# A change to a kernel

A Trainium2 kernel in raw Bass. Each change is traced through the code before it is run; then its result is given, and at the end why.

## The kernel

This version passes the check below. Parts that the changes do not touch are left out, as marked.

~~~python
from contextlib import ExitStack, contextmanager
from dataclasses import dataclass
import numpy as np
import concourse.bass as bass
from concourse import mybir
F32 = mybir.dt.float32
F32R = mybir.dt.float32r
BF16 = mybir.dt.bfloat16
ALU = mybir.AluOpType
ACT = mybir.ActivationFunctionType
AX = mybir.AxisListType
B, T, E = 2, 1024, 256
P = 128
NT = B * T // P
TB = T // P
KE = E // P
TOK = B * T
HQ, HKV, D = 32, 8, 8
G = HQ // HKV
BIG = -1.0e30
HALF = 512
# ... lines 22 to 24 left out
    before = nc.snapshot_sems()
# ... lines 26 to 58 left out
def keep_busy(nc, ps, ident, bank, count):
    for _ in range(count):
        nc.tensor.matmul(ps[:, bank, 0:P], ident[:], ident[:], start=True, stop=True)
def fetch_unit(sp, cst, dram, n, arrived, what):
    b, kv, p = n // HKV, n % HKV, n % len(cst["q"])
    for part, (first, count) in enumerate(Q_RUNS):
# ... lines 65 to 72 left out
def load_and_project(nc, ps, x_tok, xT, cst, dram, w, later):
    with phase(nc) as ctx:
        sb = lambda n, s, d=F32: ctx.enter_context(nc.sbuf_tensor(n, s, d))
        sem = lambda n: nc.alloc_semaphore(n)
# ... lines 77 to 86 left out
        RING, DEPTH = 3, 4
        rot = sb("p_rot", [P, RING, HALF])
        rest = sb("p_rest", [P, RING, HALF])
        parts = sb("p_parts", [P, DEPTH, 3, HALF], BF16)
        ident, v_aug = cst["ident"], cst["v_aug"]
# ... lines 92 to 105 left out
        def _(sp):
# ... lines 107 to 122 left out
            for m, (kind, c, n) in enumerate(jobs):
                sp.wait_ge(low, m + 1)
                cols = slice(n * HALF, (n + 1) * HALF)
                for s in range(3):
                    if kind == "q":
                        dst = dram["q"][s * D:(s + 1) * D, c * HQ // 2:(c + 1) * HQ // 2, cols].rearrange("d h t -> h d t")
                    else:
                        dst = dram["k"][s, :, cols]
# ... lines 131 to 210 left out
        def _(dve):
# ... lines 212 to 215 left out
            def split(m):
# ... lines 217 to 291 left out
    for half in range(2):
# ... lines 293 to 298 left out
def attention(nc, ctx, ps, x_tok, yT, cst, dram, ow, w):
    sb = lambda n, s, d=F32: ctx.enter_context(nc.sbuf_tensor(f"a_{n}", s, d))
    two = lambda n, s, d=F32: [sb(f"{n}{p}", s, d) for p in range(2)]
    TILES, BANKS = score_tiles(), weight_banks()
# ... lines 303 to 309 left out
    ident, step, hidden, v_aug = (cst[n] for n in ("ident", "step", "hidden", "v_aug"))
# ... lines 311 to 326 left out
    S1, ST, O = 0, 4, 7
    QK_IN, ROW_IN, MOVED = 16 * 4 * len(Q_RUNS), 16 * 3, 16 * G
    PLACE = {}
    flat = lambda v: v.rearrange("p a b -> p (a b)")
    class Engine:
# ... lines 332 to 344 left out
        def walk(self, name, do):
            order = [(t[0], t.split(".")[1], [int(i) for i in t.split(".")[2:]]) for t in ATT_ORDER[name].split()]
            age = {"A": 0, "B": 1, "C": 2, "D": 3, "E": 4}
            for stage in range(UNITS + 4):
                for part, step, args in order:
                    if 0 <= stage - age[part] < UNITS:
                        do[step](stage - age[part], *args)
    inc = lambda ins, name: ins.then_inc(SEM[name][0], 1)
    def scale(pool, n):
        if n % 4 == 3:
            b, half = n // HKV, n % HKV // 4
# ... lines 356 to 365 left out
    def sync(sp):
        E_ = Engine(sp)
        W = E_.wait
# ... lines 369 to 374 left out
        def rows(n):
# ... lines 376 to 385 left out
        def y_load(n):
            if n % 4 == 3:
# ... lines 388 to 390 left out
                b, half = n // HKV, n % HKV // 4
# ... lines 392 to 406 left out
    def gpsimd(pool):
        E_ = Engine(pool)
        W = E_.wait
# ... lines 410 to 414 left out
        def hide(n, x):
            half, j, g, heads, off, y = BANKS[x]
# ... lines 417 to 426 left out
            inc(nc.gpsimd.tensor_tensor(nrest[:, 0, :], nmT[:], nparts[:, 0, :], ALU.subtract), "rest")
# ... lines 428 to 435 left out
    def tensor(pe):
        E_ = Engine(pe)
        W = E_.wait
# ... lines 439 to 461 left out
            inc(nc.tensor.transpose(ps[0:G * TB, bank, 0:P], mx[n % 2][:, 0].rearrange("p g i -> p (g i)"), ident[:]), "turned")
        def weights(n, x):
            half, j, g, heads, off, _ = BANKS[x]
# ... lines 465 to 471 left out
        def values(n, y):
            half, j, off = [(bk[0], bk[1], bk[4]) for bk in BANKS if bk[5] == y][0]
# ... lines 474 to 489 left out
    def scalar(act):
        E_ = Engine(act)
        W = E_.wait
        def exponentials(n, x):
            half, j, g, heads, off, y = BANKS[x]
# ... lines 495 to 506 left out
    def vector(dve):
        E_ = Engine(dve)
        W = E_.wait
# ... lines 510 to 518 left out
        def both(n):
# ... lines 520 to 533 left out
class Norm:
    def __init__(self, nc, ctx, name, x_tok, cst, scaled=True):
        sb = lambda n, s, d=F32: ctx.enter_context(nc.sbuf_tensor(f"{name}_{n}", s, d))
        sem = lambda n: nc.alloc_semaphore(f"{name}_{n}")
# ... lines 538 to 541 left out
        self.stats, self.eps_in, self.rstd, self.done = sem("stats"), sem("eps_in"), sem("rstd"), sem("normed")
# ... lines 543 to 554 left out
    def statistics(self, dve, n, summed=None):
# ... lines 556 to 558 left out
        if n >= 1:
            dve.wait_ge(self.stats, n)
# ... lines 561 to 567 left out
        ins.then_inc(self.stats, 1)
    def inverse_root(self, pool, n):
        nc = self.nc
        pool.wait_ge(self.stats, n + 1)
        nc.gpsimd.tensor_scalar(self.rs[:, n % 2, 0], self.mv[:, n % 2, :, 1], EPS, None, ALU.add).then_inc(self.eps_in, 1)
# ... lines 573 to 584 left out
class Weights:
    def __init__(self, nc, ctx, w):
        sb = lambda n, s, d=F32: ctx.enter_context(nc.sbuf_tensor(f"g_{n}", s, d))
        self.w, self.n_up = w, w["up"].shape[0]
        self.arrived, self.count = ctx.enter_context(nc.semaphore("g_w_in")), 16 * (self.n_up + 5)
# ... lines 590 to 594 left out
    def fetch(self, sp):
# ... lines 596 to 600 left out
        for dst, src in loads:
            sp.dma_start(dst, src).then_inc(self.arrived, 16)
def pair_view(ps, bank):
    return ps[:, bank:bank + 2, :].rearrange("p b (h c) -> p (b h) c", c=E)
# ... lines 605 to 611 stand in the diff
W1 = P + 1
def delta_inputs(g):
    w = np.stack([g["L1_attn_" + n].reshape(KE, P, H, DK) for n in ("Wk", "Wq", "Wv", "Wg")])
    conv = np.stack([g[f"L1_attn_conv_{n}_w"].reshape(H, DK, 4) for n in "kqv"])
    bias = np.stack([g[f"L1_attn_conv_{n}_b"].reshape(H, DK) for n in "kqv"])
# ... lines 617 to 632 stand in the diff
        sb = lambda n, d: ctx.enter_context(nc.sbuf_tensor(n, [P, KE, 4, DK], d))
        self.w, self.raw = w, sb("d_wr", F32)
        self.high, self.low = ([sb(f"d_{n}{p}", F32R) for p in range(2)] for n in ("wh", "wl"))
        self.arrived, self.split = sems.enter_context(nc.semaphore("d_wr_in")), sems.enter_context(nc.semaphore("d_w_split"))
    def fetch(self, sp, h=0):
        sp.dma_start(self.raw[:].rearrange("p k i d -> p (k i d)"), self.w[h].rearrange("p k i d -> p (k i d)")).then_inc(self.arrived, 16)
    def halve(self, nc, pool, h):
        pool.wait_ge(self.arrived, 16 * (h + 1))
        nc.gpsimd.tensor_copy(self.high[h % 2][:], self.raw[:]).then_inc(self.split, 1)
        pool.wait_ge(self.split, 2 * h + 1)
        nc.gpsimd.tensor_tensor(self.low[h % 2][:], self.raw[:], self.high[h % 2][:].bitcast(F32), ALU.subtract).then_inc(self.split, 1)
class OutWeights:
    def __init__(self, nc, ctx, w):
        self.w = w
        self.wo, self.bo = ctx.enter_context(nc.sbuf_tensor("o_wo", [P, KE, E], F32)), ctx.enter_context(nc.sbuf_tensor("o_bo", [P, E], F32))
        self.arrived, self.biased = ctx.enter_context(nc.semaphore("o_w_in")), ctx.enter_context(nc.semaphore("o_biased"))
    def fetch(self, sp):
        sp.dma_start(self.wo[:], self.w["wo"].rearrange("(k p) n -> p k n", p=P)).then_inc(self.arrived, 16)
        sp.dma_start(self.bo[:], self.w["bo"].partition_broadcast(P)).then_inc(self.arrived, 16)
    def add_bias(self, nc, pool, x_tok):
        pool.wait_ge(self.arrived, 32)
        nc.gpsimd.tensor_tensor(x_tok[:], x_tok[:], self.bo[:].unsqueeze(1).to_broadcast([P, NT, E]), ALU.add).then_inc(self.biased, 1)
def middle(nc, ctx, memory, ps, x_tok, yT, xp, z, cst, ow, w, hw, scaled, reciprocal, scale):
    NU = w.n_up
    sb = lambda n, s, d=F32: memory.enter_context(nc.sbuf_tensor(f"m_{n}", s, d))
    sem = lambda n: nc.alloc_semaphore(f"m_{n}")
# ... lines 659 to 666 left out
    turned, uped, act_done = sem("turned"), sem("uped"), sem("act_done")
# ... lines 668 to 674 left out
    ident = cst["ident"]
# ... lines 676 to 681 left out
    cols = lambda n: slice(n * HALF, (n + 1) * HALF)
    def sync(sp):
        pass
    def tensor(pe):
# ... lines 686 to 696 left out
        def turn(n):
            pe.wait_ge(o_norm.done, n + 1)
            for k in range(KE):
# ... lines 700 to 703 left out
                last.then_inc(turned, 1)
# ... lines 705 to 792 left out
    def scalar(act):
        def high_x(n):
            for k in range(KE):
                act.wait_ge(turned, KE * n + k + 1)
                nc.scalar.activation(xp[:, 0, k, cols(n)], ps[:, k, :], ACT.Copy).then_inc(x_high, 1)
# ... lines 798 to 864 left out
    def vector(dve):
        def low_x(n):
            for k in range(KE):
                dve.wait_ge(x_high, KE * n + k + 1)
                nc.vector.tensor_tensor(xp[:, 1, k, cols(n)], ps[:, k, :], plain(xp[:, 0, k, cols(n)]), ALU.subtract).then_inc(x_low, 1)
        def low(m):
            n, c = m // NC, m % NC
            if m % 2 == 0:
                dve.wait_ge(h_high, m + 1)
                nc.vector.tensor_tensor(hp[:, n % 2, 1, c, :], h[:, m % DEEP], plain(hp[:, n % 2, 0, c, :]), ALU.subtract).then_inc(h_low[0], 1)
# ... lines 875 to 880 left out
        def whole_out(n):
            for k in range(KE):
# ... lines 883 to 885 left out
                nc.vector.tensor_copy(yT[:, k, cols(n)], ps[:, k, :]).then_inc(out_whole, 1)
# ... lines 887 to 894 left out
        for n in range(BLK):
            for c in range(NC):
# ... lines 897 to 900 left out
                nc.vector.scalar_tensor_tensor(h[:, m % DEEP], ps[:, UP + 2 * (m % 2) + 1, :], w.up_scale[:, 1, c:c + 1],
                                               h1[:, m % 2], ALU.mult, ALU.mult).then_inc(h_ready, 1)
# ... lines 903 to 939 left out
        nc.vector.tensor_tensor(z[:], ps[:, LOGITS, :].rearrange("p (n h) -> p n h", h=2 * H),
                                bab[:].unsqueeze(1).to_broadcast([P, NT, 2 * H]), ALU.add).then_inc(zs, 1)
    return Programs(sync, gpsimd, tensor, scalar, vector), zs
def delta_scalars(nc, ctx, ps, z, sc, cst, alpha_rows, g_rows, zs):
    sb = lambda n, s, d=F32: ctx.enter_context(nc.sbuf_tensor(f"e_{n}", s, d))
    sem = lambda n: nc.alloc_semaphore(f"e_{n}")
# ... lines 946 to 955 left out
    ident, upto, above, below = cst["ident"], cst["upto"], cst["above"], cst["below"]
# ... lines 957 to 966 left out
    def tensor(pe):
        pe.wait_ge(al_made, B)
        for j in range(2):
            nc.tensor.transpose(ps[:, 3, j * P:(j + 1) * P], al[:, j * P:(j + 1) * P], ident[:]).then_inc(al_turned, 1)
        pe.wait_ge(las, B)
        pe.wait_ge(ones_made, 1)
        flat = la[:].rearrange("p u c -> p (u c)")
        for n, m in ((1, upto), (0, above), (2, below), (3, ones)):
            nc.tensor.matmul(ps[:, 4 + n, 0:HUNITS * TB], m[:], flat, start=True, stop=True).then_inc(sums, 1)
            if n == 0:
                pe.wait_ge(decays, 1)
                for j in range(2):
                    nc.tensor.transpose(ps[:, 2, j * P:(j + 1) * P], gl[:, 1, j * P:(j + 1) * P], ident[:]).then_inc(g_turned, 1)
        keep_busy(nc, ps, ident, 0, 12)
    def scalar(act):
        nc.scalar.preload_act_table(ACT.Exp)
        act.wait_ge(mags, 1)
        nc.scalar.activation(em[:], mag[:], ACT.Exp, scale=-1.0).then_inc(exps, 1)
        for i in range(2):
            nc.scalar.activation(eb[:, i], z[:, :, i * H:(i + 1) * H], ACT.Exp, scale=-1.0).then_inc(exps, 1)
# ... lines 987 to 993 left out
    def vector(dve):
# ... lines 995 to 1004 left out
        nc.vector.scalar_tensor_tensor(mag[:], z[:, :, 0:H], -1.0, z[:, :, 0:H], ALU.mult, ALU.max).then_inc(mags, 1)
# ... lines 1006 to 1010 left out
        for b in range(B):
            nc.vector.scalar_tensor_tensor(lau[:, b], by_batch(z[:, :, 0:H])[:, b], 0.0, by_batch(ln1[:])[:, b],
                                           ALU.min, ALU.subtract).then_inc(las, 1)
# ... lines 1014 to 1016 left out
        for j in range(2):
            dve.wait_ge(g_turned, 2)
            nc.vector.tensor_scalar(gT[:, j, :], ps[:, 2, j * P:(j + 1) * P], KK, None, ALU.mult).then_inc(g_out, 1)
# ... lines 1020 to 1024 left out
        u = lambda t: t.rearrange("p (u c) -> p u c", c=TB)
        link(nc.vector.tensor_scalar(sc[:, :, S_NGEX, :], u(gl[:, 0]), -KK, None, ALU.mult))
        link(nc.vector.scalar_tensor_tensor(sc[:, :, S_BGC, :], u(gl[:, 2]), 1.0 / KK, sc[:, :, S_BETA, :], ALU.mult, ALU.mult))
        link(nc.vector.tensor_copy(sc[:, :, S_GC, :], u(gl[:, 3])))
# ... lines 1029 to 1051 stand in the diff
    two = lambda n, s, d=F32: [sb(f"{n}{p}", s, d) for p in range(2)]
    SEM = {}
    def sem(name, count, start=0):
        SEM[name] = (nc.alloc_semaphore("d_" + name), count, start)
    ident = cst["ident"]
    shapes = {"kq": [P, TB, 2, P], "gate": [P, T], "ap": [P, TB, 2, P], "tt": [P, TB, P], "ktok": [P, TB, P], "vtok": [P, TB, P]}
    kq, gate, ap, tt, ktok, vtok = ([None, None] for _ in range(6))
    kq[0] = sb("kq0", shapes["kq"])
    acc = [sb(f"acc{i}", [P, T]) for i in range(3)]
    gb = sb("gb", [P, TB, P])
    ap[0], tt[0], gate[0] = sb("ap0", shapes["ap"]), sb("tt0", shapes["tt"]), sb("gate0", shapes["gate"])
    abc, dec = sb("abc", [P, TB, W1]), sb("dec", [P, TB, W1])
# ... lines 1064 to 1078 stand in the diff
    o_sb = two("o_sb", [P, TB, P])
    o_g = two("o_g", [P, T])
    og_h, og_l = sb("og_h", [P, T], F32R), sb("og_l", [P, T], F32R)
    st6, mv = sb("st6", [P, 2, TB, 6]), sb("mv", [P, TB, 2])
    eps, zero, ve, rs, mr, nm = (sb(n, [P, TB]) for n in ("eps", "zero", "ve", "rs", "mr", "nm"))
    c_in, c_made = nc.alloc_semaphore("d_c_in"), nc.alloc_semaphore("d_c_made")
    bank_made, ln_made = nc.alloc_semaphore("d_bank_made"), nc.alloc_semaphore("d_ln_made")
    par_in = [nc.alloc_semaphore(f"d_par_in{p}") for p in range(2)]
# ... lines 1087 to 1106 stand in the diff
    flat = lambda t: t.rearrange("p c t -> p (c t)")
    NQ = P // QB
    BANK = {}
    class Engine:
# ... lines 1111 to 1116 left out
        def walk(self, name, do):
            order = [(t[0], t.split(".")[1], [int(i) for i in t.split(".")[2:]]) for t in ORDER[name].split()]
            age = {"E": 0, "L": 1, "S": 2, "O": 3, "X": 4}
            for stage in range(HUNITS + 4):
                for part, step, args in order:
                    if 0 <= stage - age[part] < HUNITS:
                        if stage == HUNITS + 3:
                            ahead[name](self.eng, (step, *args))
                        do[step](stage - age[part], *args)
    inc = lambda ins, name: ins.then_inc(SEM[name][0], 1)
# ... lines 1127 to 1129 left out
    def sync(sp):
        E_ = Engine(sp)
        W = E_.wait
        def fetch_par(h):
            sp.dma_start(par[h % 2][:], a["dpar"][h]).then_inc(par_in[h % 2], 16)
        def fetch_wo(h):
            sp.dma_start(wo[:], a["wo1"].rearrange("(h p) n -> h p n", p=P)[h]).then_inc(wo_in, 16)
        def fetch_alpha(u):
            sp.dma_start(abc[:, :, 1:], alpha_rows[u * TB:(u + 1) * TB, :].partition_broadcast(P)).then_inc(al_in, 16)
        def fetch_g(u):
            sp.dma_start(gb[:], g_rows[u * TB:(u + 1) * TB, :].partition_broadcast(P)).then_inc(gb_in, 16)
# ... lines 1141 to 1147 stand in the diff
        hw.fetch(sp, 1)
        for n in range(HUNITS - 1):
            W("dec", n, 1)
# ... lines 1151 to 1164 left out
    def gpsimd(pool):
        E_ = Engine(pool)
        W = E_.wait
# ... lines 1168 to 1172 left out
            inc(nc.gpsimd.tensor_copy(ss[p][:], sc[:, n]), "ss")
# ... lines 1174 to 1178 left out
        def split(n):
# ... lines 1180 to 1184 left out
        def wo_(n):
# ... lines 1186 to 1191 left out
            nc.gpsimd.tensor_copy(wo_h[g % 2][:], wo[:]).then_inc(wo_split, 1)
            pool.wait_ge(wo_split, 2 * g + 1)
            nc.gpsimd.tensor_tensor(wo_l[g % 2][:], wo[:], wo_h[g % 2][:].bitcast(F32), ALU.subtract).then_inc(wo_split, 1)
        def og(n, j):
# ... lines 1196 to 1198 left out
            inc(nc.gpsimd.tensor_tensor(og_l[:, c], o_g[n % 2][:, c], og_h[:, c].bitcast(F32), ALU.subtract), "og_l")
        def qg(n):
            pool.wait_ge(gb_in, 16 * (n + 1))
# ... lines 1202 to 1222 stand in the diff
            inc(nc.gpsimd.tensor_tensor(ve[:], mv[:, :, 1], eps[:], ALU.add), "ve")
            W("ve", n, 1)
            inc(nc.gpsimd.tensor_tensor(rs[:], ve[:], cst["pow_half"][:, 0:TB], ALU.pow), "rs")
            W("rs", n, 1)
            inc(nc.gpsimd.tensor_tensor(mr[:], mv[:, :, 0], rs[:], ALU.mult), "mr")
            W("mr", n, 1)
            inc(nc.gpsimd.tensor_tensor(nm[:], zero[:], mr[:], ALU.subtract), "nm")
        nc.gpsimd.memset(abc[:, :, 0:1], 0.0).then_inc(c_made, 1)
        nc.gpsimd.memset(dec[:, :, 0:1], 0.0).then_inc(c_made, 1)
# ... lines 1232 to 1241 stand in the diff
        pe.sem_inc(SEM["pw"][0], 2 * TB)
        pe.sem_inc(SEM["o_turned"][0], 4)
        pe.sem_inc(SEM["outp"][0], 8)
        def ring(n, step, reader):
            i = len(E_.ring)
# ... lines 1247 to 1257 left out
        def proj(n, i, h, k):
# ... lines 1259 to 1270 left out
        def gate_(n, h, k):
# ... lines 1272 to 1276 left out
        def pair(n, m):
# ... lines 1278 to 1284 left out
        def k_turn(n, j):
# ... lines 1286 to 1290 left out
        def v_turn(n, j):
            bank = ring(n, ("v_turn", j), ("v_tok", n, j + 1))
            W("silu", n, 3)
            for c in range(4):
                last = nc.tensor.transpose(ps[:, bank, c * P:(c + 1) * P], acc[2][:, (4 * j + c) * P:(4 * j + c + 1) * P], ident[:])
            inc(last, "v_turned")
        def packed(n, lhs, rhs):
# ... lines 1298 to 1332 stand in the diff
                for s in (0, 64):
                    last = nc.tensor.matmul(one_of(n, slice(s + QB, s + 64))[:, c, :], ap[n % 2][s:s + QB, c, 0, s + QB:s + 64],
                                            tp[n % 2][s:s + QB, c, :], start=True, stop=True)
            inc(last, "y")
        def z64(n):
# ... lines 1338 to 1346 stand in the diff
            W("off64", n, 3)
            W("diag", n, 6)
            for c in range(TB):
                last = nc.tensor.matmul(pairs_of(n, (LOWER, UPPER)[c % 2])[:, c // 2, :], ap[n % 2][0:64, c, 0, 64:P], tn[:, c, :], start=True, stop=True)
            inc(last, "y2")
        def z128(n):
# ... lines 1353 to 1357 left out
        def ks(n, c):
            W("state", n, c)
            inc(nc.tensor.matmul(ps[:, KS, 0:P], kq[n % 2][:, c, 0, :], state[:], start=True, stop=True), "ks")
        def qs(n, c):
# ... lines 1362 to 1381 left out
        def pw(n, c):
# ... lines 1383 to 1385 left out
            inc(nc.tensor.matmul(ps[:, QS, 0:P], ap[n % 2][:, c, 1, :], w_sb[:], start=(c == 0), stop=True), "pw")
        def o_turn(n, j):
# ... lines 1388 to 1392 left out
        def out(n, q):
# ... lines 1394 to 1397 left out
            W("og_l", n, q // 2 + 1)
            for t in range(2):
                c = slice((2 * q + t) * P, (2 * q + t + 1) * P)
# ... lines 1401 to 1407 stand in the diff
        W = E_.wait
        act.sem_inc(SEM["o"][0], 1)
        act.sem_inc(SEM["normed"][0], 2)
        act.sem_inc(SEM["og_h"][0], 2)
        def tap(n, i, h):
# ... lines 1413 to 1421 left out
            inc(nc.scalar.activation(acc[i][:, h * HALF:(h + 1) * HALF], ps[:, PROJ + h, :], ACT.Identity, bias=par[p][:, 12 + i:13 + i],
                                     scale=par[p][:, 4 * i + 3:4 * i + 4]), "tap")
        def gate_(n, h):
# ... lines 1425 to 1427 left out
        def silu(n, i):
# ... lines 1429 to 1431 left out
            if i == 2:
                dst, src = acc[i][:], acc[i][:]
            else:
                dst, src = kq[n % 2][:, :, i, :], acc[i][:].rearrange("p (c t) -> p c t", t=P)
            inc(nc.scalar.activation(dst, src, ACT.Silu), "silu")
        def v_turn(n, j):
            W("v_turned", n, j + 1)
            W("pw", n - 2, TB)
            inc(nc.scalar.activation(vtok[n % 2][:, 4 * j:4 * j + 4, :].rearrange("p c d -> p (c d)"), ps[:, BANK[n, "v_turn", j], :], ACT.Copy), "v_tok")
# ... lines 1441 to 1465 stand in the diff
                W("y2", n - 1, 1)
            for q in range(2):
                r = slice(q * QB, (q + 1) * QB)
                inc(nc.scalar.activation(tn[r, :, r], tp[n % 2][r], ACT.Copy), "diag")
            for q in range(NQ):
                r = slice(q * QB, (q + 1) * QB)
                inc(nc.scalar.activation(tt[n % 2][r, :, r], ttp[n % 2][r], ACT.Copy), "diag")
        def z64(n):
# ... lines 1474 to 1478 left out
        def z128(n):
# ... lines 1480 to 1485 left out
        def pw(n, c):
# ... lines 1487 to 1490 left out
        def norm(n, j):
# ... lines 1492 to 1495 left out
        def o_turn(n, j):
# ... lines 1497 to 1500 left out
            inc(nc.scalar.activation(o_g[n % 2][:, j * HALF:(j + 1) * HALF], ps[:, BANK[n, "o_turn", j], :], ACT.Identity, bias=ln2[:, 1:2],
                                     scale=ln2[:, 0:1]), "affine")
        def og(n, j):
            c = slice(j * HALF, (j + 1) * HALF)
            W("gated", n, j + 1)
# ... lines 1506 to 1512 stand in the diff
        W = E_.wait
        dve.sem_inc(SEM["gated"][0], 4)
        dve.sem_inc(SEM["added"][0], 8)
        nc.vector.memset(ps[:, INV:INV + 2, 0:TB * QB], 0.0).then_inc(bank_made, 1)
        taps = ps[:, PROJ:PROJ + 2, :].rearrange("p a b -> p (a b)")
        def conv(n, i, m):
            d, j, p = m + 1, 2 - m, n // 2 % 2
            if m == 0:
                W("tap", n, 2 * i + 2)
            else:
                W("conv", n, 3 * i + m)
            inc(nc.vector.scalar_tensor_tensor(acc[i][:, d:T], taps[:, 0:T - d], par[p][:, 4 * i + j:4 * i + j + 1],
# ... lines 1525 to 1531 stand in the diff
            inc(nc.vector.tensor_tensor_scan(flat(dec), flat(abc), flat(dec), 0.0, ALU.mult, ALU.add), "dec")
        def pair(n, m):
            W("pair", n, m + 1)
            if m == 0:
                W("dec", n, 1)
            d = dec[:, 2 * m:2 * m + 2, 0:P]
            both = bass.AP(d.tensor, d.offset, [[TB * W1, P], [W1, 2], [1, 2], [1, P]])
            inc(nc.vector.tensor_tensor(ap[n % 2][:, 2 * m:2 * m + 2], ps[:, BANK[n, "pair", m], :].rearrange("p (c i t) -> p c i t", c=2, i=2), both,
                                        ALU.mult), "ap")
        def k_turn(n, j):
            W("k_turned", n, j + 1)
# ... lines 1543 to 1567 stand in the diff
                                               ALU.mult, ALU.add), "r")
        def s_(n, c):
            W("s", n, c + 1)
            if c == 0:
                ins = nc.vector.tensor_copy(state[:], ps[:, KS, 0:P])
# ... lines 1573 to 1575 left out
        def pw(n, c):
            W("o", n, c + 1)
            inc(nc.vector.bn_stats(st6[:, n % 2, c, :], o_sb[n % 2][:, c, :]), "stats")
        def stats(n):
# ... lines 1580 to 1584 left out
        def o_turn(n, j):
            W("affine", n, j + 1)
            c = slice(j * HALF, (j + 1) * HALF)
            inc(nc.vector.scalar_tensor_tensor(o_g[n % 2][:, c], gate[n % 2][:, c], 1.0, o_g[n % 2][:, c], ALU.add, ALU.mult), "gated")
        def out(n, q):
            t = n % 2 * TB + 2 * q
            xs = x_tok[:, t:t + 2, :]
# ... lines 1592 to 1598 stand in the diff
    DEPTH = 4
    sb = lambda n, s, d=F32: memory.enter_context(nc.sbuf_tensor(f"l_{n}", s, d))
    sem = lambda n: nc.alloc_semaphore(f"l_{n}")
# ... lines 1602 to 1606 left out
    sb("rest", [P, (4 * 2 * KE * TOK - used) // 4])
# ... lines 1608 to 1615 left out
    turned, uped = sem("turned"), sem("uped")
# ... lines 1617 to 1620 left out
    ident = cst["ident"]
# ... lines 1622 to 1625 left out
    def sync(sp):
        waits(sp, "silu", 3)
        waits(sp, "v_turned", 2)
        waits(sp, "qg", 1)
# ... lines 1630 to 1632 left out
        waits(sp, "gproj", 2)
# ... lines 1634 to 1640 left out
    def turn(pe, n):
        pe.wait_ge(w_norm.done, n + 1)
        if n == 0:
            waits(pe, "conv", 9)
        for k in range(KE):
# ... lines 1646 to 1649 left out
            last.then_inc(turned, 1)
# ... lines 1651 to 1716 left out
    def high_x(act, n):
        for k in range(KE):
            act.wait_ge(turned, KE * n + k + 1)
            if n >= 2:
                act.wait_ge(uped, NC * (n - 1))
            nc.scalar.activation(xp[:, n % 2, 0, k, :], ps[:, k, :], ACT.Copy).then_inc(x_high, 1)
    def scalar(act):
        def high(m):
# ... lines 1725 to 1730 left out
            nc.scalar.activation(hp[n % 2][:, 0, c, :], h[:, m % DEPTH], ACT.Copy).then_inc(h_high, 1)
        act.wait_ge(scale_in, 48)
        for n in range(BLK):
            for c in range(NC):
# ... lines 1735 to 1738 left out
                nc.scalar.activation(h[:, m % DEPTH], ps[:, up_bank(m), :], ACT.Relu, scale=up_scale[:, c:c + 1]).then_inc(h_ready, 1)
# ... lines 1740 to 1754 left out
    def gpsimd(pool):
        def low(m):
            n, c = m // NC, m % NC
            pool.wait_ge(h_high, m + 1)
            nc.gpsimd.tensor_tensor(hp[n % 2][:, 1, c, :], h[:, m % DEPTH], plain(hp[n % 2][:, 0, c, :]), ALU.subtract).then_inc(h_low[1], 1)
# ... lines 1760 to 1827 left out
    return Programs(sync, gpsimd, tensor, scalar, vector), {"PE": ahead_tensor, "ACT": ahead_scalar, "POOL": ahead_gpsimd, "DVE": ahead_vector}
def constants():
    rows, cols = np.arange(P)[:, None], np.arange(P)[None, :]
# ... lines 1831 to 1843 left out
def build(nc, a, out):
    ctx = ExitStack()
    with ctx:
        sb = lambda n, s, d=F32: ctx.enter_context(nc.sbuf_tensor(n, s, d))
        ps = ctx.enter_context(nc.psum_tensor("ps", [P, 8, HALF], F32))
        x_tok = sb("x_tok", [P, NT, E])
        cst = {"ident": sb("ident", [P, P]), "pow_half": sb("pow_half", [P, 8])}
# ... lines 1851 to 1855 left out
        cst["in"], cst["in_n"] = ctx.enter_context(nc.semaphore("c_in")), 80
        cst["first_in"] = ctx.enter_context(nc.semaphore("a_qk_in0"))
# ... lines 1858 to 1861 left out
        for name in ("above", "upto", "below"):
            cst[name] = first_ffn.enter_context(nc.sbuf_tensor(name, [P, P], F32))
# ... lines 1864 to 1870 left out
        for name, shape, kind in (("step", [P, P + P // 2], BF16), ("hidden", [P, 2, P], BF16),
                                  ("step_in", [P, P + P // 2], F32), ("hidden_in", [P, 2, P], F32)):
            cst[name] = layer.enter_context(nc.sbuf_tensor(name, shape, kind))
        cst["v_aug"] = layer.enter_context(nc.sbuf_tensor("v_aug", [P, NT, HKV, VW], F32))
        for name, shape in (("q", [P, 2, T]), ("k", [P, T])):
            cst[name] = [layer.enter_context(nc.sbuf_tensor(f"{name}_{p}", shape, BF16)) for p in range(4)]
# ... lines 1877 to 1925 left out
~~~

## The check

Each version is built for the chip and then run in the instruction-level simulator with its race detector on. The run must end, and the outputs must be finite and agree with the reference within bounds. A version can fail by a data race, a semaphore race, a deadlock, NaN or inf, wrong values, a read of memory that it has not written, or a refusal by the build. The simulator fills memory that was never written with NaN and refuses most reads of bytes that still belong to an earlier tile.

## Change 1, to the kernel above

~~~diff
--- before.py
+++ after.py
@@ -605,7 +605,7 @@
 H, DK = 16, 128
 HUNITS = B * H
 QB = 32
-SMALL = 8
+HB, WAYS, STEPS = QB // 2, 4, 3
 S_BETA, S_NGEX, S_BGC, S_GC = range(4)
 NS = 4
 KK = 1.0 / DK
@@ -617,16 +617,16 @@
     par = np.concatenate([conv.transpose(1, 2, 0, 3).reshape(H, DK, 12), bias.transpose(1, 2, 0),
                           np.zeros((H, DK, 1), np.float32)], 2)
     rows, cols = np.arange(P)[:, None], np.arange(P)[None, :]
-    r, c = np.arange(P)[:, None] % QB, np.arange(QB)[None, :]
-    small = r // SMALL == c // SMALL
-    minus = [-(small & (c > r)).astype(np.float32), -(~small & (c > r)).astype(np.float32)]
+    half = np.arange(P) % QB // HB
+    column = WAYS * np.arange(HB // WAYS)[None, :] + np.arange(P)[:, None] % WAYS
+    unit = np.broadcast_to((column[:, :, None, None] == np.arange(HB)).astype(np.float32), (P, HB // WAYS, 2, HB))
     return {
         "dw": w.transpose(3, 2, 1, 0, 4), "dpar": par, "wab": np.concatenate([g["L1_attn_Wa"], g["L1_attn_Wb"]], 1),
         "bab": np.concatenate([g["L1_attn_ba"], g["L1_attn_bb"]]), "ln": np.stack([g["L1_attn_ln_w"], g["L1_attn_ln_b"]], 1),
         "wo1": g["L1_attn_Wo"],
         "c_below": (rows > cols).astype(np.float32),
-        "c_minus": np.stack(minus, 1),
-        "c_eye": (r == c).astype(np.float32),
+        "c_half": np.stack([half == 0, half == 1, -1.0 * half], 1).astype(np.float32),
+        "c_unit": unit,
     }
 class HeadWeights:
     def __init__(self, nc, ctx, w, sems):
@@ -1029,23 +1029,23 @@
     return Programs(sync, gpsimd, tensor, scalar, vector)
 ORDER = {
     "PE": """
-        O.gate.1.1  O.ks.5 O.pw.4 S.qd.1 S.v_turn.0 O.w.5 X.o_turn.1  S.oc.1 O.qs.5 O.pw.5 O.s.5 L.proj.1.0.0 L.proj.1.0.1
+        O.gate.1.1  O.ks.5 O.pw.4 S.y32 S.v_turn.0 O.w.5 X.o_turn.1  S.z32 O.qs.5 O.pw.5 O.s.5 L.proj.1.0.0 L.proj.1.0.1
         O.ks.6 S.y64 S.k_turn.0 O.w.6 L.proj.1.1.0 L.proj.1.1.1 O.qs.6 O.s.6 O.pw.6 S.z64 O.ks.7 S.v_turn.1 X.out.0 O.w.7 S.y128 O.qs.7 O.pw.7
         S.k_turn.1 S.z128 L.proj.2.0.0 L.proj.2.0.1 L.proj.2.1.0 S.w.0 L.pair.0 S.s.0 L.pair.1 L.proj.2.1.1 S.ks.1 L.pair.2 L.pair.3 S.pw.0 S.w.1
-        S.gate.0.0 S.qs.1 S.s.1 S.gate.0.1 S.pw.1 S.ks.2 X.out.1 X.out.2 S.qs.2 S.w.2  L.sq.0 S.s.2 S.pw.2 E.proj.0.0.0 E.proj.0.0.1
-         E.proj.0.1.0 S.ks.3 L.qd.0  S.w.3 X.out.3 E.proj.0.1.1 S.qs.3 S.s.3 S.pw.3 L.oc.0  S.ks.4 S.gate.1.0 O.o_turn.0
-        S.w.4 S.qs.4 L.sq.1 S.s.4""",
+        S.gate.0.0 S.qs.1 S.s.1 S.gate.0.1 S.pw.1 S.ks.2 X.out.1 X.out.2 S.qs.2 S.w.2 S.s.2 S.pw.2 E.proj.0.0.0 E.proj.0.0.1
+         E.proj.0.1.0 S.ks.3 S.w.3 X.out.3 E.proj.0.1.1 S.qs.3 S.s.3 S.pw.3 S.ks.4 S.gate.1.0 O.o_turn.0
+        S.w.4 S.qs.4 S.s.4""",
     "ACT": """
         O.z64 O.v_turn.1 X.pw.6 X.w.7 O.y128 S.silu.0 X.pw.7 O.z128 S.silu.1 S.tap.2.0 O.w.0 S.tap.2.1 O.pw.0 O.w.1 S.blocks O.gate.0 O.pw.1 O.w.2
-         S.sq.0 X.norm.0 X.norm.1 O.pw.2 L.tap.0.0 O.w.3 L.tap.0.1 S.silu.2 O.pw.3  O.w.4 S.sq.1 X.o_turn.0 O.gate.1 S.v_turn.0
-        O.pw.4 O.w.5 X.o_turn.1 X.og.0 O.pw.5 S.diag L.tap.1.0 O.w.6 S.y64 L.tap.1.1 X.og.1""",
+         X.norm.0 X.norm.1 O.pw.2 L.tap.0.0 O.w.3 L.tap.0.1 S.silu.2 O.pw.3  O.w.4 S.spread X.o_turn.0 O.gate.1 S.v_turn.0
+        O.pw.4 O.w.5 X.o_turn.1 S.y32 X.og.0 O.pw.5 S.diag L.tap.1.0 O.w.6 S.y64 L.tap.1.1 X.og.1""",
     "DVE": """
-        X.o_turn.0  S.oc.1 O.s.5 O.ks.6 X.o_turn.1 O.pw.2 S.k_turn.0 O.pw.3 O.pw.4 O.s.6 L.conv.1.0 O.ks.7 O.pw.5 L.conv.1.1 L.conv.1.2
-        S.k_turn.1 O.pw.6 X.out.0 O.pw.7 L.decay S.s.0 L.pair.0 L.pair.1 S.ks.1 O.stats L.pair.2 L.pair.3 L.conv.2.0 S.s.1 L.conv.2.1 S.ks.2 L.first
-        L.conv.2.2  X.out.1 S.s.2 L.sq.0 S.pw.0  S.pw.1 S.ks.3 X.out.2 L.qd.0  X.out.3 S.s.3 E.conv.0.0 S.ks.4 L.oc.0
-         E.conv.0.1 S.s.4 L.sq.1 E.conv.0.2 S.ks.5  L.qd.1""",
+        X.o_turn.0  S.columns S.turned S.whole O.s.5 O.ks.6 X.o_turn.1 O.pw.2 S.k_turn.0 O.pw.3 O.pw.4 O.s.6 L.conv.1.0 O.ks.7 O.pw.5 L.conv.1.1 L.conv.1.2
+        S.k_turn.1 O.pw.6 X.out.0 O.pw.7 L.decay S.s.0 L.pair.0 L.pair.1 S.ks.1 O.stats L.pair.2 L.pair.3 L.conv.2.0 S.s.1 L.conv.2.1 S.ks.2 L.lanes
+        L.conv.2.2  X.out.1 S.s.2 S.pw.0  S.pw.1 S.ks.3 X.out.2 X.out.3 S.s.3 E.conv.0.0 S.ks.4
+         E.conv.0.1 S.s.4 E.conv.0.2 S.ks.5""",
     "POOL": """
-        X.wo X.stats S.blocks S.one L.split X.og.0 S.qg X.og.1 L.scalars""",
+        X.wo X.stats S.solve.0 S.solve.1 S.solve.2 S.solve.3 S.solve.4 L.split X.og.0 S.qg X.og.1 L.scalars""",
 }
 def delta_heads(nc, memory, ps, x_tok, xp, sc, cst, a, hw, alpha_rows, g_rows, ahead):
     sb = lambda n, s, d=F32: memory.enter_context(nc.sbuf_tensor(f"d_{n}", s, d))
@@ -1064,15 +1064,16 @@
     ktok[0], vtok[0] = sb("ktok0", shapes["ktok"]), sb("vtok0", shapes["vtok"])
     for t, name in ((kq, "kq"), (gate, "gate"), (ap, "ap"), (tt, "tt"), (ktok, "ktok"), (vtok, "vtok")):
         t[1] = sb(name + "1", shapes[name])
-    minus, eye = sb("minus", [P, 2, QB]), sb("eye", [P, QB])
+    half, unit = sb("half", [P, 3]), sb("unit", [P, HB // WAYS, 2, HB])
     ln, ln2 = sb("ln", [P, 2]), sb("ln2", [P, 2])
     wh, wl, w_split = hw.high, hw.low, hw.split
     wo, wo_h, wo_l = sb("wo", [P, E]), two("wo_h", [P, E], F32R), two("wo_l", [P, E], F32R)
     par = two("par", [P, 16])
     ss = two("ss", [P, NS, TB])
-    ad, above, below = sb("ad", [P, TB, QB]), sb("above", [P, 2, TB, QB]), sb("below", [P, 2, TB, QB])
-    tp, ttp, ym = (two(n, [P, TB, QB]) for n in ("tp", "ttp", "ym"))
-    sq = sb("sq", [P, 2, TB, QB])
+    ad, lane = sb("ad", [P, TB, QB]), sb("lane", [P, QB, QB])
+    inv, term, first_term = (sb(n, [P, HB // WAYS, 2, HB]) for n in ("inv", "term", "first_term"))
+    cols, yh = sb("cols", [P, TB, HB]), sb("yh", [P, TB, HB])
+    tp, ttp, ym = two("tp", [P, TB, QB]), two("ttp", [P, TB, QB]), sb("ym", [P, TB, QB])
     ty = sb("ty", [P, TB, 64])
     tn, y2 = ty[0:64], ty[64:P]
     state, r_sb, w_sb = sb("state", [P, P]), sb("r_sb", [P, P]), sb("w_sb", [P, P])
@@ -1087,20 +1088,19 @@
     wo_in, wo_split = nc.alloc_semaphore("d_wo_in"), nc.alloc_semaphore("d_wo_split")
     al_in, gb_in = nc.alloc_semaphore("d_al_in"), nc.alloc_semaphore("d_gb_in")
     for name, count, start in (
-            ("proj", 6, 0), ("gproj", 2, 0), ("pair", 4, 0), ("k_turned", 2, 0), ("v_turned", 2, 0), ("sq", 2, 0), ("qd", 2, 0), ("oc", 2, 0), ("y", 1, 0), ("z", 1, 0), ("y2", 1, 0),
+            ("proj", 6, 0), ("gproj", 2, 0), ("pair", 4, 0), ("k_turned", 2, 0), ("v_turned", 2, 0), ("y32", 1, 0), ("z32", 1, 0), ("y", 1, 0), ("z", 1, 0), ("y2", 1, 0),
             ("z2", 1, 0), ("ks", 7, 0), ("w", 8, 0), ("pw", 8, 16), ("s", 7, 0),
             ("o_turned", 2, 4), ("outp", 4, 8),
-            ("tap", 6, 0), ("graw", 2, 0), ("silu", 3, 0), ("v_tok", 2, 0), ("ad", 4, 0), ("p1", 2, 0), ("ym", 1, 0), ("diag", 6, 0), ("off64", 3, 0), ("y2_out", 2, 0),
+            ("tap", 6, 0), ("graw", 2, 0), ("silu", 3, 0), ("v_tok", 2, 0), ("ad", 4, 0), ("spread", 2, 0), ("yh", 1, 0), ("ym", 1, 0), ("diag", 6, 0), ("off64", 3, 0), ("y2_out", 2, 0),
             ("off128", 2, 0), ("w_out", 8, 0), ("o", 8, 1), ("normed", 2, 2), ("affine", 2, 0),
-            ("conv", 9, 0), ("dec", 1, 0), ("ap", 4, 0), ("k_tok", 2, 0), ("below", 1, 0), ("p1t", 2, 0), ("s1", 2, 0), ("p2t", 2, 0), ("tp", 2, 0), ("ttp", 2, 0),
+            ("conv", 9, 0), ("dec", 1, 0), ("ap", 4, 0), ("k_tok", 2, 0), ("lane", 1, 0), ("cols", 1, 0), ("tp", 1, 0), ("ttp", 2, 0),
             ("r", 7, 0), ("state", 7, 0), ("stats", 8, 0), ("mv", 1, 0),
             ("gated", 2, 4), ("og_h", 2, 2), ("og_l", 2, 4), ("added", 4, 8),
-            ("ss", 1, 0), ("eyeb", 1, 0), ("qg", 1, 0), ("above", 1, 0), ("s0", 1, 0),
+            ("ss", 1, 0), ("eyeb", 1, 0), ("qg", 1, 0), ("solved", 2 * HB - 2, 0),
             ("ve", 1, 0), ("rs", 1, 0), ("mr", 1, 0), ("nm", 1, 1)):
         sem(name, count, start)
     PROJ, RING, INV, KS, QS = 0, 2, 4, 6, 7
     one_of = lambda n, rows=slice(0, P): ps[rows, INV + n % 2, 0:TB * QB].rearrange("p (c t) -> p c t", t=QB)
-    two_of = lambda n: ps[:, INV + n % 2, :].rearrange("p (w c t) -> p w c t", w=2, t=QB)
     UPPER, LOWER = slice(0, 64), slice(64, P)
     pairs_of = lambda n, rows: ps[rows, INV + n % 2, 0:TB // 2 * 64].rearrange("p (c t) -> p c t", t=64)
     every_other = lambda v, o: v.rearrange("p (c o) t -> p o c t", o=2)[:, o]
@@ -1141,7 +1141,7 @@
         fetch_par(0)
         fetch_alpha(0)
         fetch_g(0)
-        for dst, name in ((minus, "c_minus"), (eye, "c_eye"), (ln, "ln")):
+        for dst, name in ((half, "c_half"), (unit, "c_unit"), (ln, "ln")):
             sp.dma_start(dst[:], a[name]).then_inc(c_in, 16)
         fetch_wo(0)
         fetch_par(1)
@@ -1202,21 +1202,27 @@
             W("pair", n, TB // 2)
             q = kq[n % 2][:, :, 1, :]
             inc(nc.gpsimd.tensor_tensor(q, q, gb[:], ALU.mult), "qg")
-        def blocks(n):
-            if n == 0:
+        def solve(n, j):
+            if n == 0 and j == 0:
                 pool.wait_ge(c_in, 48)
                 nc.gpsimd.tensor_scalar(ln2[:], ln[:], 0.5, None, ALU.mult).then_inc(ln_made, 1)
-            if n >= 1:
-                W("below", n - 1, 1)
-                W("sq", n - 1, 1)
-            W("ad", n, NQ)
-            both = [P, 2, TB, QB]
-            inc(nc.gpsimd.tensor_tensor(above[:], ad[:].unsqueeze(1).to_broadcast(both), minus[:].unsqueeze(2).to_broadcast(both), ALU.mult), "above")
-        def plus_one(n):
-            W("below", n, 1)
-            if n >= 1:
-                W("s1", n - 1, 2)
-            inc(nc.gpsimd.tensor_tensor(sq[:, 1], below[:, 0], eye[:].unsqueeze(1).to_broadcast([P, TB, QB]), ALU.add), "s0")
+                W("cols", n - 1, 1)
+                W("lane", n, 1)
+            for i in range(STEPS * j, STEPS * (j + 1)):
+                known, rows = i // WAYS + 1, HB - 1 - i
+                below = lane[:, i + 1:i + 2, i:i + 1]
+                below = bass.AP(below.tensor, below.offset, [[QB * QB, P], [0, known], [HB * QB + HB, 2], [QB, rows]])
+                source, product = (unit, first_term) if i == 0 else (inv, term)
+                if i >= 1:
+                    W("solved", n, 2 * i)
+                inc(nc.gpsimd.tensor_tensor(product[:, 0:known, :, i + 1:], below,
+                                            source[:, 0:known, :, i:i + 1].to_broadcast([P, known, 2, rows]), ALU.mult), "solved")
+                W("solved", n, 2 * i + 1)
+                if i == 0:
+                    inc(nc.gpsimd.tensor_tensor(inv[:], unit[:], first_term[:], ALU.subtract), "solved")
+                else:
+                    rest = inv[:, 0:known, :, i + 1:]
+                    inc(nc.gpsimd.tensor_tensor(rest, rest, term[:, 0:known, :, i + 1:], ALU.subtract), "solved")
         def stats(n):
             W("normed", n - 1, 2)
             W("mv", n, 1)
@@ -1232,10 +1238,11 @@
         nc.gpsimd.memset(tn, 0.0).then_inc(c_made, 1)
         for p in range(2):
             nc.gpsimd.memset(tt[p][:], 0.0).then_inc(c_made, 1)
+        nc.gpsimd.memset(first_term[:], 0.0).then_inc(c_made, 1)
         nc.gpsimd.memset(eps[:], EPS * KK).then_inc(c_made, 1)
         nc.gpsimd.memset(zero[:], 0.0).then_inc(c_made, 1)
-        pool.wait_ge(c_made, 7)
-        E_.walk("POOL", {"scalars": scalars, "split": split, "qg": qg, "blocks": blocks, "one": plus_one, "stats": stats, "wo": wo_, "og": og})
+        pool.wait_ge(c_made, 8)
+        E_.walk("POOL", {"scalars": scalars, "split": split, "qg": qg, "solve": solve, "stats": stats, "wo": wo_, "og": og})
     def tensor(pe):
         E_ = Engine(pe)
         W = E_.wait
@@ -1298,35 +1305,19 @@
             for c in range(TB):
                 for q in range(NQ):
                     r = slice(q * QB, (q + 1) * QB)
-                    last = nc.tensor.matmul(one_of(n, r)[:, c, :], lhs(c, r), rhs[r, c, :], start=True, stop=True)
+                    last = nc.tensor.matmul(one_of(n, r)[:, c, 0:HB], lhs[r, c, :], rhs[r, c, 0:HB], start=True, stop=True)
             return last
-        def squares(n, i):
-            if n < 2 and i == 0:
+        def y32(n):
+            if n < 2:
                 pe.wait_ge(bank_made, 1)
-            if i == 0:
-                if n == 0:
-                    keep_busy(nc, ps, ident, KS, 18)
-                W("below", n, 1)
-                inc(packed(n, lambda c, r: above[r, 0, c, :], below[:, 0]), "sq")
-            else:
-                W("ttp", n, 1)
-                inc(packed(n, lambda c, r: ttp[n % 2][r, c, :], below[:, 1]), "sq")
-        def quads(n, i):
-            if i == 0:
-                W("s0", n, 1)
-            else:
-                W("tp", n, 1)
-            W("p1", n, i + 1)
-            W("p1t", n, i + 1)
-            for c in range(TB):
-                for q in range(NQ):
-                    r = slice(q * QB, (q + 1) * QB)
-                    last = nc.tensor.matmul(two_of(n)[r, :, c, :], ym[n % 2][r, c, :], sq[r, :, c, :], start=True, stop=True)
-            inc(last, "qd")
-        def octets(n, i):
-            W("s1", n, i + 1)
-            W("p2t", n, i + 1)
-            inc(packed(n, lambda c, r: ym[n % 2][r, c, :], tp[n % 2]), "oc")
+            if n == 0:
+                keep_busy(nc, ps, ident, KS, 18)
+            W("spread", n, 2)
+            inc(packed(n, ad, tp[n % 2]), "y32")
+        def z32(n):
+            W("ttp", n, 1)
+            W("yh", n, 1)
+            inc(packed(n, ttp[n % 2], yh), "z32")
         def y64(n):
             W("ttp", n, 2)
             for c in range(TB):
@@ -1338,9 +1329,9 @@
             W("ym", n, 1)
             for c in range(TB):
                 for s in (0, 64):
-                    last = nc.tensor.matmul(one_of(n, slice(s, s + QB))[:, c, :], ym[n % 2][s + QB:s + 64, c, :],
+                    last = nc.tensor.matmul(one_of(n, slice(s, s + QB))[:, c, :], ym[s + QB:s + 64, c, :],
                                             ttp[n % 2][s + QB:s + 64, c, :], start=True, stop=True)
-                last = nc.tensor.matmul(one_of(n, slice(QB, 64))[:, c, :], ttp[n % 2][QB:64, c, :], ym[n % 2][QB:64, c, :],
+                last = nc.tensor.matmul(one_of(n, slice(QB, 64))[:, c, :], ttp[n % 2][QB:64, c, :], ym[QB:64, c, :],
                                         start=True, stop=True)
             inc(last, "z")
         def y128(n):
@@ -1401,7 +1392,7 @@
                 for i, (o, wp) in enumerate(((og_h, wo_h), (og_h, wo_l), (og_l, wo_h))):
                     last = nc.tensor.matmul(ps[:, bank, t * E:(t + 1) * E], o[:, c], wp[g][:], start=(i == 0), stop=(i == 2))
             inc(last, "outp")
-        E_.walk("PE", {"proj": proj, "gate": gate_, "pair": pair, "k_turn": k_turn, "v_turn": v_turn, "sq": squares, "qd": quads, "oc": octets, "y64": y64, "z64": z64,
+        E_.walk("PE", {"proj": proj, "gate": gate_, "pair": pair, "k_turn": k_turn, "v_turn": v_turn, "y32": y32, "z32": z32, "y64": y64, "z64": z64,
                        "y128": y128, "z128": z128, "ks": ks, "qs": qs, "w": w_, "s": s_, "pw": pw, "o_turn": o_turn, "out": out})
     def scalar(act):
         E_ = Engine(act)
@@ -1441,25 +1432,34 @@
         def blocks(n):
             W("ap", n, TB // 2)
             if n >= 1:
-                W("above", n - 1, 1)
+                W("lane", n - 1, 1)
+                W("y32", n - 1, 1)
             for q in range(NQ):
                 r = slice(q * QB, (q + 1) * QB)
                 inc(nc.scalar.activation(ad[r], ap[n % 2][r, :, 0, r], ACT.Copy), "ad")
-        def squares(n, i):
-            W("sq", n, i + 1)
-            if i == 0 and n >= 1:
-                W("qd", n - 1, 2)
-            inc(nc.scalar.activation(sq[:, 0], one_of(n), ACT.Copy), "p1")
+        def spread(n):
+            if n == 0:
+                act.wait_ge(c_in, 48)
+            W("cols", n, 1)
+            for i in range(2):
+                inc(nc.scalar.activation(tp[n % 2][:, :, i * HB:(i + 1) * HB], cols[:], ACT.Copy, scale=half[:, i:i + 1]), "spread")
+        def y32(n):
+            W("y32", n, 1)
+            if n >= 1:
+                W("z32", n - 1, 1)
+            inc(nc.scalar.activation(yh[:], one_of(n)[:, :, 0:HB], ACT.Copy, scale=half[:, 2:3]), "yh")
         def y64(n):
             W("y", n, 1)
-            inc(nc.scalar.activation(ym[n % 2][:], one_of(n), ACT.Copy), "ym")
+            if n >= 1:
+                W("z", n - 1, 1)
+            inc(nc.scalar.activation(ym[:], one_of(n), ACT.Copy), "ym")
         def y128(n):
             W("y2", n, 1)
             for o, rows in enumerate((LOWER, UPPER)):
                 inc(nc.scalar.activation(every_other(y2, o), pairs_of(n, rows), ACT.Copy), "y2_out")
         def diag(n):
             if n == 0:
-                act.wait_ge(c_made, 7)
+                act.wait_ge(c_made, 8)
             W("ttp", n, 2)
             W("pw", n - 2, TB)
             if n >= 1:
@@ -1506,7 +1506,7 @@
             W("outp", n - 1, 2 * j + 2)
             inc(nc.scalar.activation(og_h[:, c], o_g[n % 2][:, c], ACT.Copy), "og_h")
         nc.scalar.preload_act_table(ACT.Silu)
-        E_.walk("ACT", {"tap": tap, "gate": gate_, "silu": silu, "v_turn": v_turn, "blocks": blocks, "sq": squares, "y64": y64, "y128": y128, "diag": diag, "z64": z64, "z128": z128,
+        E_.walk("ACT", {"tap": tap, "gate": gate_, "silu": silu, "v_turn": v_turn, "blocks": blocks, "spread": spread, "y32": y32, "y64": y64, "y128": y128, "diag": diag, "z64": z64, "z128": z128,
                         "w": w_, "pw": pw, "norm": norm, "o_turn": o_turn, "og": og})
     def vector(dve):
         E_ = Engine(dve)
@@ -1525,7 +1525,7 @@
                                                acc[i][:, d:T], ALU.mult, ALU.add), "conv")
         def decay(n):
             if n == 0:
-                dve.wait_ge(c_made, 7)
+                dve.wait_ge(c_made, 8)
             dve.wait_ge(al_in, 16 * (n + 1))
             W("eyeb", n, 1)
             flat = lambda t: t[:].rearrange("p c t -> p (c t)")
@@ -1543,25 +1543,24 @@
             W("ss", n, 1)
             inc(nc.vector.tensor_tensor(ktok[n % 2][:, 4 * j:4 * j + 4, :], ps[:, BANK[n, "k_turn", j], :].rearrange("p (c d) -> p c d", d=P),
                                         ss[n % 2][:, S_BGC, 4 * j:4 * j + 4].unsqueeze(2).to_broadcast([P, 4, P]), ALU.mult), "k_tok")
-        def first_(n):
-            W("above", n, 1)
-            if n >= 1:
-                W("sq", n - 1, 2)
-            inc(nc.vector.transpose(below[:].rearrange("p i c t -> p (i c t)"), above[:].rearrange("p i c t -> p (i c t)")), "below")
-        def squares(n, i):
-            W("p1", n, i + 1)
-            inc(nc.vector.transpose(flat(ym[n % 2][:]), flat(sq[:, 0])), "p1t")
-        def quads(n, i):
-            W("qd", n, i + 1)
-            inc(nc.vector.transpose(flat(ym[n % 2][:]), flat(two_of(n)[:, 0])), "p2t")
-            inc(nc.vector.tensor_tensor(tp[n % 2][:], sq[:, 1], two_of(n)[:, 1], ALU.add), "s1")
-        def octets(n, i):
-            W("oc", n, i + 1)
-            W("s1", n, i + 1)
-            whole = sq[:, 1] if i == 0 else tp[n % 2][:]
-            inc(nc.vector.tensor_tensor(whole, tp[n % 2][:], one_of(n), ALU.add), "tp")
-            W("tp", n, i + 1)
-            inc(nc.vector.transpose(flat(ttp[n % 2][:]), flat(whole)), "ttp")
+        def lanes(n):
+            W("ad", n, NQ)
+            W("solved", n - 1, 2 * HB - 2)
+            spread = bass.AP(ad[:].tensor, ad[:].offset, [[TB * QB, P], [1, QB], [QB, TB], [0, WAYS]])
+            inc(nc.vector.transpose(lane[:].rearrange("p t (c w) -> p t c w", w=WAYS), spread), "lane")
+        def columns(n):
+            W("solved", n, 2 * HB - 2)
+            W("spread", n - 1, 2)
+            inc(nc.vector.transpose(cols[:].rearrange("p c (k w) -> p k c w", w=WAYS), inv[:].rearrange("p k b r -> p k (b r)")), "cols")
+        def turned(n):
+            W("spread", n, 2)
+            inc(nc.vector.transpose(flat(ttp[n % 2][:]), flat(tp[n % 2][:])), "ttp")
+        def whole(n):
+            W("z32", n, 1)
+            left = tp[n % 2][:, :, 0:HB]
+            inc(nc.vector.tensor_tensor(left, left, one_of(n)[:, :, 0:HB], ALU.add), "tp")
+            W("tp", n, 1)
+            inc(nc.vector.transpose(flat(ttp[n % 2][:]), flat(tp[n % 2][:])), "ttp")
         def ks(n, c):
             W("ks", n, c)
             inc(nc.vector.scalar_tensor_tensor(r_sb[:], ps[:, KS, 0:P], ss[n % 2][:, S_NGEX, c:c + 1], vtok[n % 2][:, c, :],
@@ -1592,7 +1591,7 @@
             W("outp", n, q + 1)
             W("added", n - 2, q + 1)
             inc(nc.vector.tensor_tensor(xs, xs, ps[:, BANK[n, "out", q], :].rearrange("p (i c) -> p i c", c=E), ALU.add), "added")
-        E_.walk("DVE", {"conv": conv, "decay": decay, "pair": pair, "k_turn": k_turn, "first": first_, "sq": squares, "qd": quads, "oc": octets,
+        E_.walk("DVE", {"conv": conv, "decay": decay, "pair": pair, "k_turn": k_turn, "lanes": lanes, "columns": columns, "turned": turned, "whole": whole,
                         "ks": ks, "s": s_, "pw": pw, "stats": stats, "o_turn": o_turn, "out": out})
     return Programs(sync, gpsimd, tensor, scalar, vector), waits
 def last_layer(nc, memory, ps, x_tok, cst, w, out, waits):
~~~

### Trace

1. Hunks in order.
- Constants: `HB, WAYS, STEPS = 16, 4, 3` replace `SMALL`. Inputs `c_half` [P,3] and `c_unit` [P,4,2,16] replace `c_minus` and `c_eye`.
- `ORDER`: all four lists change. PE gets `S.y32`, `S.z32`; ACT `S.spread`, `S.y32`; DVE `S.columns S.turned S.whole`, `L.lanes`; POOL `S.solve.0` to `.4`.
- Buffers: `lane`, `inv`, `term`, `first_term`, `cols`, `yh` are added; `above`, `below`, `sq` go; `ym` becomes single.
- Semaphores: `y32`, `z32`, `spread` 2, `yh`, `lane`, `cols`, `solved` 30 are new; `tp` now counts 1 and `ttp` stays 2.
- sync: the constant loads are renamed, still three DMAs.
- POOL: `solve(n, j)` replaces `blocks` and `plus_one`. One more memset raises `c_made` to 8.
- PE: `packed` writes 16 columns; `y32` and `z32` are new.
- ACT: waits of `blocks`, and `spread`, `y32`, `y64`.
- DVE: `lanes`, `columns`, `turned`, `whole`.

2. Space. Removed bytes per partition: minus 256, eye 128, above 2048, below 2048, sq 2048, one ym 1024, so 7552. Added: half 12, unit 512, lane 4096, three of 512 for inv, term and first_term (4*2*16*4), cols 512, yh 512, so 7180. The total does not grow.

3. Does `lanes` place data as `solve` expects? `spread` has free dims [1,32],[32,8],[0,4], so block t holds 32 columns (c,w). A 32x32 block transpose gives lane[32q+4c+w, t, j] = ad[32q+j, c, t]. The `unit` column is 4k + p%4 = 4k+w, which matches. `below` starts at (i+1, i), steps 16*32+16 to the second half and 32 down the rows. At i=0 there are 15 rows with known=1; at i=7, known=2 and 8 rows; at i=14, known=4 and 1 row, with last t=31. All stay inside the 1024-element row, whose partition step is `QB * QB` = 1024. Dim 0 alone moves partitions.

4. Arithmetic and counts. x[i+1:] -= L[i+1:, i]·x[i] is forward substitution; a column above `i` has x[i]=0, so the limit `known` is sound. Five calls of three steps give 15 steps and 30 increments, equal to `2 * HB - 2`. `inv` is fully written at i=0 from `unit` minus `first_term`; the memset supplies the part of `first_term` the product does not write. `W("solved", n, 2*i+1)` and `W("solved", n, 2*i)` order each Pool instruction after the last.

5. `columns` gives cols[32q+16b+r, c, 4k+w] = X_b[r, 4k+w]. `spread` masks by `half` to blockdiag(X0,X1). `y32` gives L times the left columns; `half[:, 2]` negates the lower half and zeroes the upper; `z32` multiplies by tp through ttp, and `whole` adds -X1·L10·X0. That is the right inverse. Two builder questions remain: the `columns` transpose takes a [P,4,8,4] output with a [P,4,32] input, and Copy takes a pointer scale. Element counts agree; the Trainium skill does not say that either is refused.

6. PSUM bank 4 or 5. `packed` now leaves columns 16:32 unwritten, yet `y64` on ACT reads all 32. The DVE memset of `ps[:, INV:INV + 2, 0:TB * QB]` wrote them, and PE waits on `bank_made` for n<2. The bank passes PE y32 → ACT (`yh`) → PE z32 → DVE (`z32`) → PE y64 (`ttp` 2). No two engines share it at once.

7. `c_made` memsets: abc, dec, tn, two tt, first_term, eps, zero make 8. All three printed waits now say 8.

8. Reuse of single buffers. `ad`: `blocks` waits `lane` and `y32` of n-1. `lane`: `lanes(n)` waits `solved` n-1 at 30. `cols`: `columns(n)` waits `spread` n-1. `yh`: waits `z32` n-1. `ym`: waits `z` n-1. `tp[n % 2]`: ACT `diag(n-2)` and `y64(n-2)` precede it and waited for DVE and PE. These writer-side waits are present.

9. Reader side of `lane`, and writer side of `inv`. The lines are
`if n == 0 and j == 0:` then, all at the same indent, `pool.wait_ge(c_in, 48)`, the `ln2` op, `W("cols", n - 1, 1)`, `W("lane", n, 1)`.
Both W lines belong to the `if`, so they run only at n=0, j=0. There `cols` of unit -1 has nothing to wait for, and `lane` of unit 0 is the only lane wait. What orders `solve(1, 0)` after `lanes(1)`?

10. Trace stage 3, where S has unit 1 and X has unit -1 (skipped). Pool's first instruction of the stage is `solve(1, 0)`, i=0: it reads `lane` and `unit` and writes `first_term`. With i=0 there is no `solved` wait. The previous Pool work, in stage 2, is solve(0,*), `L.split`(1), `S.qg`(0) waiting on `pair` 0 and `gb_in`, then `L.scalars`(1). DVE writes `lane` in `L.lanes`(1), late in stage 2, after `L.decay`, the `L.pair` steps and `S.ks.2`. `lanes(1)` also needs `ad` from ACT `blocks`(1), which waits on `ap` of unit 1. The waits of `split` and `scalars` are partly left out, but both are steps of L, and `scalars` yields `ss` and `eyeb`, which `decay` awaits (`W("eyeb", n, 1)`). DVE walks `decay(1)` before `lanes(1)`. So Pool `scalars(1)` cannot wait for lane 1 without a cycle, and `split(1)` stands before it on Pool.

11. Could a later unit be covered by `X.stats`? At unit n it waits on `mv` of n-2, made by `O.stats` in the previous stage, ahead of `L.lanes`(n) in the DVE list. That does not cover it. `X.wo` has left-out waits, but for n=1 it is skipped. So DVE's write of `lane` for unit 1 and Pool's read of it are unordered; different engines have no order without a semaphore.

12. The same gap on `inv`: `solve(1, 0)` writes `inv` with no wait for `cols` 0. `columns(0)` reads it on DVE in stage 2, and no printed Pool wait in between clearly includes it. It is the secondary fault.

13. Deadlock check, since DVE runs `columns`, `turned`, `whole` back to back. `columns` needs Pool solves, which sit early in its list. `turned` needs ACT `spread`, after `O.w.4`, which is fed by `ks.4` results of the prior stage. `whole` needs PE `z32`, after `O.w.5`, fed by `S.ks.5` of the prior stage, and ACT `y32`, after `X.o_turn.1`, which PE issues before `z32`. No cycle shows, and the missing waits only loosen things.

14. Weighing. The algebra, counts, space and bank handover hold. The lane wait guards unit 0 alone, while units 1 to 31 read `lane` with nothing ordering the DVE transpose before the Pool product. With the detector on, this should be reported as a data race on SBUF `lane` (or `inv`) before wrong values are compared. A builder refusal of the new transpose shapes is the lesser possibility.

Verdict before the run: it fails with a data race (chance of passing: 4 in 100).

### Result

The version failed with a data race.

~~~text
RaceCondition: Single-core race (core 0)
WRITE(d_inv) without proper synchronization with prior op READ(d_inv) which is DVE instruction #627, but this WRITE is only synchronized with DVE instructions through #622.
Prior Instruction I-29609 : DVE StreamTranspose wait:S[d_spread]>=0 out=[dt.float32@d_cols_set:[[128, 128], [4, 4], [16, 8], [1, 4]]] in=[dt.float32@d_inv_set:[[128, 128], [1, 128]]]  update:S[d_cols]++1
Current Instruction I-10782 :  PL TensorTensor wait:S[d_solved]>=31 out=[dt.float32@d_inv_set:[[128, 128], [1, 128]]] in=[dt.float32@d_unit_set:[[128, 128], [1, 128]], dt.float32@d_first_term_set:[[128, 128], [1, 128]]] op=AluOpType.subtract  update:S[d_solved]++1
~~~

## Trying a fix

Step 12 found this fault: `solved`>=31 marks the `d_inv` subtraction of `solve(1, 0)`, and `columns(0)`, waiting `spread`>=0, is DVE #627, beyond the #622 ordered. Step 9 names the indentation of both W lines, so `lane` needs the same mend.

~~~diff
--- before.py
+++ after.py
@@ -1207,4 +1207,5 @@
                 pool.wait_ge(c_in, 48)
                 nc.gpsimd.tensor_scalar(ln2[:], ln[:], 0.5, None, ALU.mult).then_inc(ln_made, 1)
+            if j == 0:
                 W("cols", n - 1, 1)
                 W("lane", n, 1)
~~~

Each unit's first product now follows the DVE read of the old `inv` and the DVE write of the new `lane`; the four later calls inherit both orders. Nothing changes for unit 0, nor any count or space. A new deadlock is the risk, but `lanes(n)` and `columns(n - 1)` need only Pool steps that stand before `solve(n, 0)`. Likely left-out waits and the untested unit handovers on `tp` and PSUM leave some doubt. Chance of passing: 85 in 100.

The patched version deadlocked.

~~~text
DeadlockException: Deadlock detected!
simulate(): machine quiescent with 43 timeline(s) still parked — deadlock:
  core 0 I-10474: parked on SemWait { wait: SyncWait { sync_type: semaphore, id: 169, ant_name: Some("d_qg"), wait_mode: sem_ge_imm, wait_value: Some(3), wait_reg: None }, receive_overhead_ns: 0 }
  core 0 I-10929: parked on SemWait { wait: SyncWait { sync_type: semaphore, id: 164, ant_name: Some("d_og_h"), wait_mode: sem_ge_imm, wait_value: Some(3), wait_reg: None }, receive_overhead_ns: 8 }
  core 0 I-14338: parked on DeviceAcquire { device: Engine { engine: PE, component: WAIT_STAGE }, role: OTHER, parts: DeviceParts { mask: 65535, mode: 0 } }
  core 0 I-14338: parked on SemWait { wait: SyncWait { sync_type: semaphore, id: 140, ant_name: Some("d_spread"), wait_mode: sem_ge_imm, wait_value: Some(6), wait_reg: None }, receive_overhead_ns: 29 }
[cut]
~~~

### A second try, on top of the first

The first fault is gone; a cycle it hid now shows. The message is cut, but `d_spread`>=6 is PE `y32(2)` and `d_og_h`>=3, counting the start of 2, is Pool `og(0, 0)`, behind the solves of unit 2. In stage 4 the scalar list of the change puts `S.spread` before `X.o_turn.0`: `spread(2)` waits for `cols`. On DVE `S.columns`, which makes `cols`, stands behind `X.o_turn.0`, whose unit 0 waits for `affine` from the scalar `o_turn(0, 0)`, queued behind `spread(2)`. Stages 2 and 3 have no X unit. `d_qg`>=3 likely waits behind Pool's stall. A repair can let `affine` come first: swapping the two scalar steps does, still ahead of `S.v_turn.0`, whose transposes PE issues after `y32`.

~~~diff
--- before.py
+++ after.py
@@ -1038,5 +1038,5 @@
     "ACT": """
         O.z64 O.v_turn.1 X.pw.6 X.w.7 O.y128 S.silu.0 X.pw.7 O.z128 S.silu.1 S.tap.2.0 O.w.0 S.tap.2.1 O.pw.0 O.w.1 S.blocks O.gate.0 O.pw.1 O.w.2
-         X.norm.0 X.norm.1 O.pw.2 L.tap.0.0 O.w.3 L.tap.0.1 S.silu.2 O.pw.3  O.w.4 S.spread X.o_turn.0 O.gate.1 S.v_turn.0
+         X.norm.0 X.norm.1 O.pw.2 L.tap.0.0 O.w.3 L.tap.0.1 S.silu.2 O.pw.3  O.w.4 X.o_turn.0 S.spread O.gate.1 S.v_turn.0
         O.pw.4 O.w.5 X.o_turn.1 S.y32 X.og.0 O.pw.5 S.diag L.tap.1.0 O.w.6 S.y64 L.tap.1.1 X.og.1""",
     "DVE": """
~~~

The scalar `o_turn` needs only the transposes that PE issued as `O.o_turn.0` one stage earlier, so the chain becomes `affine`, DVE `X.o_turn.0`, `columns`, `spread`, `y32`. The later steps `S.y32`, `S.z32` and `S.whole` then follow without a cycle that the printed waits show. No count or space changes. Left-out waits, and a race between units that share a parity, which no run has reached yet, are the remaining risks. Chance of passing: 77 in 100.

The patched version passed the check.

The patched version passed, so the run bears out both repairs: the waits each unit takes in `solve`, and `spread` behind `o_turn`. It was not run on a chip. The patch cures both faults and gives up only issuing `spread` ahead of `o_turn`; putting `S.columns` before `X.o_turn.0` on DVE is an untried alternative. "needs only the transposes" is too narrow: `scale=ln2[:, 0:1]` reads `ln2` too, and the step's waits are left out, so that was a guess. "which no run has reached yet" is too broad: in the deadlocked run PE already stood at `y32(2)`, behind `S.blocks`(2) and `S.spread`(2) on the scalar engine, and unit 2 had taken over `ap[0]` from unit 0. Only the handovers after that point, such as that of `tp[0]`, were untested. That `d_og_h`>=3 is Pool's `og(0, 0)` is read from the count, since the waits of that step are left out, and the cut message shows neither the scalar nor the DVE wait of the cycle; those two are printed in the code. No run tested the `lane` wait alone.

## Why change 1 failed

Two rules decide the case. The Trainium skill's architecture overview says that engines run in parallel and are ordered only by semaphores. Before the change, Pool's `blocks` took `W("ad", n, NQ)` for every unit and `W("below", n - 1, 1)` from unit 1 on. For units from 2 on, `W("mv", n, 1)` in `X.stats` still orders Pool after `columns` of the unit before, since `O.stats` follows `S.columns` on DVE, but not after the later `L.lanes`.

The second rule concerns in-order lists: a wait is satisfiable only if its producer does not stand, on its own engine, behind a step that needs, directly or through other engines, something queued after the wait. The old lists had no `columns` and `spread` pair to close such a cycle around `X.o_turn.0`.

A chip can be harmed too: by the first fault, `columns(0)` could read unit 1's values and Pool a stale `lane`; by the second, the kernel would hang. The skill's page on hangs names unsatisfiable waits as a usual cause. Neither was run on a chip.

The trace in hindsight. Steps 9 and 12 decided the first run: the indentation, then `solve(1, 0)` writing `inv` before `columns(0)` is known to have read it. Step 12's "It is the secondary fault" misranks it, and step 14 put `lane` first. The `lane` gap is real in the printed code, but no run reported it.

Step 13's "No cycle shows" is false. It traced what `columns`, `turned` and `whole` need, but not the step before them on DVE: `X.o_turn.0` needs the scalar `o_turn`, which stood behind `S.spread`. The race stopped the first run at unit 1, before any X unit existed, and so hid this.

Step 2's 7552 and 7180 bytes, step 4's 30 increments and step 7's 8 memsets hold on recount. Step 10 rested partly on the left-out waits of `split` and `scalars`; for `inv` the first message settles the point. Step 5's doubts about the transpose shape and the pointer scale are settled for the build and the simulator by the pass.

To carry over. When a step is split into calls `(n, j)` that reuse single buffers, check that every unit is ordered, by its own wait or by an earlier one on the same engine, before the first call that touches each buffer. A wait for data loaded once, such as `c_in`, may stay under a first-unit guard; a wait on a handover that recurs may not, unless another wait covers the later units. Check both directions: data ready to read, and the old reader finished before the overwrite. Then, for each new handover between in-order lists, walk what stands in front of both the producer and the waiter, in a stage where every part is active.
